# Quantised two-stage depthwise and pointwise convolution with ReLU and residual add

A Trainium2 kernel in raw Bass, and a series of changes to it. Each change is traced through the code, then its result is given.

The kernel makes five passes over a batch of images: the absolute maximum of `x`, the first depthwise convolution, the range of the first pointwise product, that product again with ReLU and the second depthwise convolution, and the last pointwise product with ReLU and the addition of `x`. The sync queue loads rings of chunks, ScalarE requantises, evacuates PSUM and stores, VectorE casts codes into padded bf16 images and gathers maxima, and TensorE runs the convolutions as matmuls with banded matrices. Between passes GpSimd reduces a maximum over partitions and VectorE derives the next scale; the integer results rest in the DRAM tensors `ints1` and `ints2`. Chunk buffers are views into one `arena`, reused by slot number. Ordering between queues comes from explicit semaphores with counted waits, many of which start from a `HEAD` constant so that the first uses of a slot pass freely.

## The inputs

The reference program's inputs, by name, type and shape:

~~~text
x: float32 [8, 128, 192, 192]
L0_conv_w1: float32 [128, 1, 3, 3]
L0_conv_b1: float32 [128]
L0_conv_p1: float32 [128, 128, 1, 1]
L0_conv_pb1: float32 [128]
L0_conv_w2: float32 [128, 1, 3, 3]
L0_conv_b2: float32 [128]
L0_conv_p2: float32 [128, 128, 1, 1]
L0_conv_pb2: float32 [128]
~~~

## The kernel

This version passes the check below.

~~~python
from contextlib import ExitStack
import concourse.bass as bass
from concourse import mybir
ALU = mybir.AluOpType
ACT = mybir.ActivationFunctionType
AX = mybir.AxisListType
F32 = mybir.dt.float32
BF16 = mybir.dt.bfloat16
I16 = mybir.dt.int16
RMAX = bass.bass_isa.ReduceOp.max
P = 128
NG = 2
ROWS_PER_CHUNK = 16
QMAX_ACT, QMAX_W = 127.0, 7.0
SCALE_FLOOR = 1e-8
CONV1, CONV2 = 0, 1
A_MID, B_MID, A_EDGE, B_EDGE = range(4)
EVEN, ODD, LOW, UP, IDENT = range(5)
def separable_convs(nc, x, dw_w, dw_b, pw_w, pw_b, masks, parity, out):
    NB, C, H, W = x.shape
    HC = C // NG
    NPOS = H // 2
    CH = ROWS_PER_CHUNK
    NCH = NPOS // CH
    CE = CH * W
    SE = CE // 2
    SP_ = CH // 2
    NSTEP = NCH * 2 * NG
    PITCH = W + 2
    IMG = (NPOS + 1) * PITCH + 4
    LEAD = 2
    NBANK = SE // 512
    PAIR = 2 * W
    assert C == P and HC * 2 == P and NCH * CH == NPOS and NBANK * 512 == SE and NCH % 6 == 0
    x_flat = x.rearrange("b c h w -> (b c h w)").rearrange("(n p f) -> n p f", p=P, f=CE)
    x_rp = x.rearrange("b (g c) (j r) w -> b g r c j w", g=NG, r=2)
    out_rp = out.rearrange("b (g c) (j r) w -> b g r c j w", g=NG, r=2)
    ints1 = nc.dram_tensor("ints1", (NB, P, NG, NPOS * W), I16, kind="Internal").ap()
    ints2 = nc.dram_tensor("ints2", (NB, P, NG, NPOS * W), I16, kind="Internal").ap()
    with ExitStack() as ctx:
        def sb(name, shape, dt):
            return ctx.enter_context(nc.sbuf_tensor(name, shape, dt))
        def sem(name):
            return ctx.enter_context(nc.semaphore(name))
        dww = sb("dww", [P, 2, NG, 9], F32)
        dwb = sb("dwb", [P, 2, NG], F32)
        pwb = sb("pwb", [P, 2, NG], F32)
        par = sb("par", [P, 2], F32)
        w_int = sb("w_int", [P, 2, NG, 9], I16)
        dwq = sb("dwq", [P, 2, NG, 9], F32)
        conv_mat = sb("conv_mat", [P, 2, NG, 3, 4, P], BF16)
        pw_mat = sb("pw_mat", [P, 2, NG, NG, P], BF16)
        col = sb("col", [P, 64], F32)
        ARENA = 45000
        arena = sb("arena", [P, ARENA], F32)
        def view(at, words, dt):
            assert at + words <= ARENA
            v = arena[:, at:at + words]
            return v if dt is F32 else v.bitcast(dt)
        IW = IMG // 2
        assert IMG % 2 == 0
        xring = [view(k * CE, CE, F32) for k in range(6)]
        at = 6 * CE
        xcode = [view(at + k * CE // 2, CE // 2, I16) for k in range(2)]
        at += CE
        stage1 = [view(at + k * CE // 2, CE // 2, I16) for k in range(3)]
        at += 3 * CE // 2
        acc1 = [[view(at + (2 * g + m) * CE // 2, CE // 2, I16) for m in range(2)] for g in range(NG)]
        at += 4 * CE // 2
        img1 = view(at, IW, BF16)
        at = 7 * CE
        mask_sb = view(at, 5 * P, F32).rearrange("p (k m) -> p k m", k=5)
        at += 5 * P
        pww = view(at, 4 * P, F32).rearrange("p (v g n) -> p v g n", v=2, g=NG)
        at += 4 * P
        pw_int = view(at, 2 * P, I16).rearrange("p (v g n) -> p v g n", v=2, g=NG)
        at += 2 * P
        pwq = view(at, 4 * P, F32).rearrange("p (v g n) -> p v g n", v=2, g=NG)
        at += 4 * P
        band = [view(at + k * P, P, F32) for k in range(2)]
        at += 2 * P
        pw_rows = view(at, 4 * P, BF16).rearrange("p (v o i n) -> p v o i n", v=2, o=NG, i=NG)
        at += 4 * P
        ident = view(at, P // 2, BF16)
        yint = [view(k * CE, CE, I16).rearrange("p (g n) -> p g n", g=NG) for k in range(3)]
        ycode3 = [view((3 + k) * CE, CE, BF16).rearrange("p (g n) -> p g n", g=NG) for k in range(2)]
        ycode4 = [view((2 + k) * CE, CE, BF16).rearrange("p (g n) -> p g n", g=NG) for k in range(2)]
        at = 4 * CE
        relu_int = [view(at + k * SE // 2, SE // 2, I16) for k in range(2)]
        at += SE
        stage2 = [[view(at + (2 * g + k) * CE // 2, CE // 2, I16) for k in range(2)] for g in range(NG)]
        at += 4 * CE // 2
        acc2 = [[view(at + (2 * g + m) * CE // 2, CE // 2, I16) for m in range(2)] for g in range(NG)]
        at += 4 * CE // 2
        img2 = [view(at + g * IW, IW, BF16) for g in range(NG)]
        ycode5 = [view((3 + k) * CE, CE, BF16).rearrange("p (g n) -> p g n", g=NG) for k in range(2)]
        xring5 = [view((5 + k) * CE, CE, F32) for k in range(4)]
        yout = [view((9 + k) * CE, CE, F32) for k in range(4)]
        def rows(img, first, count):
            return img[:, LEAD + first * PITCH:LEAD + (first + count) * PITCH].rearrange(
                "p (j w) -> p j w", w=PITCH)[:, :, 0:W]
        def shifted(img, first, count, kw):
            s = LEAD + first * PITCH + kw - 1
            return img[:, s:s + count * PITCH].rearrange("p (j w) -> p j w", w=PITCH)[:, :, 0:W]
        psum = ctx.enter_context(nc.psum_tensor("psum", [P, 8, 512], F32))
        used = [0]
        def cols(n):
            used[0] += n
            assert used[0] <= 64
            return col[:, used[0] - n:used[0]]
        xmax6, xmax_acc = cols(6), cols(6)
        part4, glob4 = cols(4), cols(4)
        wscale, winv = cols(4), cols(4)
        part, glob = cols(4), cols(4)
        ascale, ainv = cols(4), cols(4)
        comb = cols(4)
        requant = cols(4)
        rbias = cols(6)
        cand = cols(4)
        ymax = sb("ymax", [P, NSTEP], F32)
        ymax_acc = sb("ymax_acc", [P, NSTEP], F32)
        params_in = sem("params_in")
        dve_chain = sem("dve_chain")
        pool_chain = sem("pool_chain")
        w_part = sem("w_part")
        w_glob = sem("w_glob")
        w_codes = sem("w_codes")
        conv_mats = sem("conv_mats")
        pw_rows_ready = sem("pw_rows_ready")
        pw_turned = sem("pw_turned")
        pw_mats = sem("pw_mats")
        part_ready = sem("part_ready")
        glob_ready = sem("glob_ready")
        scale_ready = sem("scale_ready")
        p1_in = [sem(f"p1_in{k}") for k in range(6)]
        p1_reduced = sem("p1_reduced")
        p1_folded = sem("p1_folded")
        p2_clear = sem("p2_clear")
        p2_in = [sem(f"p2_in{k}") for k in range(6)]
        p2_quant = sem("p2_quant")
        p2_cast = sem("p2_cast")
        p2_wrap = sem("p2_wrap")
        p2_conv = sem("p2_conv")
        p2_evac = sem("p2_evac")
        p2_stats = sem("p2_stats")
        p2_stored = [sem(f"p2_stored{k}") for k in range(3)]
        p3_in = [sem(f"p3_in{k}") for k in range(3)]
        p3_quant = sem("p3_quant")
        p3_codes = sem("p3_codes")
        p3_pw = sem("p3_pw")
        p3_reduced = sem("p3_reduced")
        p3_folded = sem("p3_folded")
        p4_clear = sem("p4_clear")
        p4_in = [sem(f"p4_in{k}") for k in range(2)]
        p4_quant = sem("p4_quant")
        p4_codes = sem("p4_codes")
        p4_pw = sem("p4_pw")
        p4_relu = sem("p4_relu")
        p4_cast = sem("p4_cast")
        p4_wrap = sem("p4_wrap")
        p4_conv = sem("p4_conv")
        p4_evac = sem("p4_evac")
        p4_stats = sem("p4_stats")
        p4_stored = [[sem(f"p4_stored{g}{k}") for k in range(2)] for g in range(NG)]
        p5_in = [sem(f"p5_in{k}") for k in range(3)]
        p5_xin = [sem(f"p5_xin{k}") for k in range(4)]
        p5_quant = sem("p5_quant")
        p5_codes = sem("p5_codes")
        p5_pw = sem("p5_pw")
        p5_relu = sem("p5_relu")
        p5_sum = sem("p5_sum")
        p5_stored = [sem(f"p5_stored{k}") for k in range(4)]
        G2 = 2 * NCH
        HEAD2_CONV = G2
        HEAD2_EVAC = 2
        HEAD2_STATS = 3
        HEAD2_CAST = 2
        HEAD3_CODES = 3
        HEAD3_PW = 8
        HEAD3_RED = 2
        HEAD4_CODES = 2
        HEAD4_PW = 8
        HEAD4_CAST = 2
        HEAD4_CONV = 2 * NSTEP
        HEAD4_EVAC = 2
        HEAD4_STATS = 8
        HEAD5_CODES = 3
        HEAD5_PW = 8
        HEAD5_RELU = 2
        HEAD5_SUM = 8
        NX = NB * NG * NCH
        NC = NB * NCH
        NS = NB * NSTEP
        block = ctx.enter_context(nc.Block())
        @block.sync
        def _(sp):
            for dst, src in ((dww[:], dw_w), (dwb[:], dw_b), (pwb[:], pw_b), (par[:], parity),
                             (pww, pw_w), (mask_sb, masks)):
                sp.dma_start(dst, src).then_inc(params_in, 16)
            for k in range(6):
                sp.dma_start(xring[k], x_flat[k]).then_inc(p1_in[k], 16)
            with sp.Fori(1, NX // 6) as n:
                for k in range(6):
                    sp.wait_ge(p1_reduced, 6 * n + (k - 5))
                    sp.dma_start(xring[k], x_flat[6 * n + k]).then_inc(p1_in[k], 16)
            def load_x(ring, s, arrived, b, g, p0, count, at=0):
                for r in range(2):
                    sp.dma_start(ring[s][r:r + P - 1:2, at * W:(at + count) * W].rearrange("c (j w) -> c j w", w=W),
                                 x_rp[b, g, r, :, p0:p0 + count, :]).then_inc(arrived[s], 16)
            for k in range(NCH):
                sp.wait_ge(p1_reduced, NX - 5 + k)
                load_x(xring, k, p2_in, 0, 0, k * CH, CH)
            for k in range(NCH):
                sp.wait_ge(p2_quant, k + 1)
                load_x(xring, k, p2_in, 0, 1, k * CH, CH)
            with sp.Fori(1, NB) as b:
                for g in range(NG):
                    for k in range(NCH):
                        sp.wait_ge(p2_quant, 2 * NCH * b + ((g - 1) * NCH + k + 1))
                        load_x(xring, k, p2_in, b, g, k * CH, CH)
            for k in range(3):
                sp.wait_ge(p2_stored[k], 16 * (NX // 3))
            sp.wait_ge(p2_stats, HEAD2_STATS + NX)
            with sp.Fori(0, NB) as i:
                for c in range(NCH):
                    sp.wait_ge(p3_codes, NCH * i + (c + 1))
                    sp.dma_start(yint[c % 3], ints1[i, :, :, c * CE:(c + 1) * CE]).then_inc(p3_in[c % 3], 16)
            sp.wait_ge(p3_codes, HEAD3_CODES + NC)
            with sp.Fori(0, NB) as i:
                for c in range(NCH):
                    sp.wait_ge(p4_codes, NCH * i + (c + 1))
                    sp.dma_start(yint[c % 2], ints1[i, :, :, c * CE:(c + 1) * CE]).then_inc(p4_in[c % 2], 16)
            for g in range(NG):
                for k in range(2):
                    sp.wait_ge(p4_stored[g][k], 16 * (NC // 2))
            sp.wait_ge(p4_stats, HEAD4_STATS + 4 * NC)
            sp.wait_ge(p4_conv, HEAD4_CONV + 2 * NS)
            with sp.Fori(0, NB) as i:
                for c in range(NCH):
                    sp.wait_ge(p5_codes, NCH * i + (c + 1))
                    sp.dma_start(yint[c % 3], ints2[i, :, :, c * CE:(c + 1) * CE]).then_inc(p5_in[c % 3], 16)
                    for g in range(NG):
                        m = 2 * c + g
                        sp.wait_ge(p5_sum, 4 * NCH * i + (4 * c + g + 3))
                        n = min(CH, NPOS - 1 - c * CH)
                        load_x(xring5, m % 4, p5_xin, i, g, c * CH + 1, n)
                        if n < CH:
                            load_x(xring5, m % 4, p5_xin, i, g, 0, 1, at=n)
        @block.gpsimd
        def _(pool):
            done = [0]
            def link(ins):
                done[0] += 1
                ins.then_inc(pool_chain, 1)
                pool.wait_ge(pool_chain, done[0])
            pool.wait_ge(w_part, 1)
            nc.gpsimd.partition_all_reduce(glob4, part4, P, RMAX).then_inc(w_glob, 1)
            pool.wait_ge(w_codes, 1)
            diag = {A_MID: (IDENT, 0), B_MID: (IDENT, 2)}
            for v in range(2):
                diag[A_EDGE] = (EVEN if v == CONV1 else ODD, 0)
                diag[B_EDGE] = (ODD if v == CONV1 else EVEN, 2)
                for g in range(NG):
                    for kw in range(3):
                        for kind in (A_MID, B_MID, A_EDGE, B_EDGE):
                            mask, kh = diag[kind]
                            side = LOW if kh == 0 else UP
                            link(nc.gpsimd.tensor_scalar(band[0], mask_sb[:, mask, :],
                                                         dwq[:, v, g, 3 * kh + kw:3 * kh + kw + 1], None, ALU.mult))
                            link(nc.gpsimd.tensor_scalar(band[1], mask_sb[:, side, :],
                                                         dwq[:, v, g, 3 + kw:4 + kw], None, ALU.mult))
                            link(nc.gpsimd.tensor_tensor(conv_mat[:, v, g, kw, kind, :], band[0], band[1], ALU.add))
            pool.nop().then_inc(conv_mats, 1)
            for k in range(4):
                pool.wait_ge(part_ready, k + 1)
                nc.gpsimd.partition_all_reduce(glob[:, k:k + 1], part[:, k:k + 1], P, RMAX).then_inc(glob_ready, 1)
        @block.vector
        def _(dve):
            done = [0]
            def link(ins):
                done[0] += 1
                ins.then_inc(dve_chain, 1)
                dve.wait_ge(dve_chain, done[0])
            dve.wait_ge(params_in, 6 * 16)
            for v in range(2):
                nc.vector.tensor_reduce(part4[:, v:v + 1], dww[:, v], AX.XY, ALU.max, apply_absolute_value=True)
                last = nc.vector.tensor_reduce(part4[:, 2 + v:3 + v], pww[:, v], AX.XY, ALU.max,
                                               apply_absolute_value=True)
            last.then_inc(w_part, 1)
            nc.vector.memset(xmax_acc, 0.0)
            nc.vector.memset(ymax_acc[:], -3.0e38)
            nc.vector.tensor_copy(ident, mask_sb[:, IDENT, :])
            dve.wait_ge(w_glob, 1)
            link(nc.vector.tensor_scalar(wscale, glob4, 1.0 / QMAX_W, SCALE_FLOOR, ALU.mult, ALU.max))
            link(nc.vector.reciprocal(winv, wscale))
            for v in range(2):
                nc.vector.tensor_scalar(w_int[:, v], dww[:, v], winv[:, v:v + 1], None, ALU.mult)
                last = nc.vector.tensor_scalar(pw_int[:, v], pww[:, v], winv[:, 2 + v:3 + v], None, ALU.mult)
            link(last)
            nc.vector.tensor_scalar(dwq[:], w_int[:], QMAX_W, -QMAX_W - 1, ALU.min, ALU.max)
            link(nc.vector.tensor_scalar(pwq, pw_int, QMAX_W, -QMAX_W - 1, ALU.min, ALU.max))
            for v in range(2):
                for o in range(NG):
                    for i in range(NG):
                        pairs = pw_rows[:, v, o, i, :].rearrange("p (c s) -> p c s", s=2)
                        for s in range(2):
                            last = nc.vector.tensor_scalar(pairs[:, :, s], pwq[:, v, o, i * HC:(i + 1) * HC],
                                                           par[:, s:s + 1], None, ALU.mult)
            last.then_inc(w_codes, 1)
            def scales(k, factor_w, bias, n_bias):
                dve.wait_ge(glob_ready, k + 1)
                link(nc.vector.tensor_scalar(ascale[:, k:k + 1], glob[:, k:k + 1], 1.0 / QMAX_ACT, SCALE_FLOOR,
                                             ALU.mult, ALU.max))
                link(nc.vector.reciprocal(ainv[:, k:k + 1], ascale[:, k:k + 1]))
                if k:
                    link(nc.vector.tensor_scalar(requant[:, k:k + 1], comb[:, k - 1:k], ainv[:, k:k + 1], None, ALU.mult))
                    link(nc.vector.tensor_scalar(rbias[:, 2 * k - 2:2 * k], bias, ainv[:, k:k + 1], None, ALU.mult))
                nc.vector.tensor_scalar(comb[:, k:k + 1], ascale[:, k:k + 1], factor_w, None, ALU.mult).then_inc(scale_ready, 1)
            with dve.Fori(0, NX // 6) as n:
                for k in range(6):
                    dve.wait_ge(p1_in[k], 16 * n + 16)
                    if k == 0:
                        dve.wait_ge(p1_folded, n)
                    nc.vector.tensor_reduce(xmax6[:, k:k + 1], xring[k], AX.X, ALU.max,
                                            apply_absolute_value=True).then_inc(p1_reduced, 1)
                dve.wait_ge(p1_reduced, 6 * n + 6)
                nc.vector.tensor_tensor(xmax_acc, xmax_acc, xmax6, ALU.max).then_inc(p1_folded, 1)
            dve.wait_ge(p1_folded, NX // 6)
            nc.vector.tensor_reduce(part[:, 0:1], xmax_acc, AX.X, ALU.max).then_inc(part_ready, 1)
            dve.wait_ge(conv_mats, 1)
            dve.wait_ge(pw_turned, 1)
            nc.vector.memset(img1, 0.0)
            for g in range(NG):
                nc.vector.memset(acc1[g][0], -32768.0)
                last = nc.vector.memset(acc1[g][1], 32767.0)
            last.then_inc(p2_clear, 1)
            dve.wait_ge(p2_clear, 1)
            scales(0, wscale[:, 0:1], None, 0)
            dve.sem_inc(p2_stats, HEAD2_STATS)
            dve.sem_inc(p2_cast, HEAD2_CAST)
            def cast1(b, u):
                g, k = divmod(u, NCH)
                n = 2 * NCH * b + u
                dve.wait_ge(p2_quant, n + 1)
                dve.wait_ge(p2_conv, 2 * n + 2)
                if k == 0:
                    dve.wait_ge(p2_wrap, NG * b + g)
                nc.vector.tensor_copy(rows(img1, k * CH, CH),
                                      xcode[u % 2].rearrange("p (j w) -> p j w", w=W)).then_inc(p2_cast, 1)
                if k == NCH - 1:
                    dve.wait_ge(p2_cast, HEAD2_CAST + n + (2 - NCH))
                    nc.vector.tensor_copy(rows(img1, NPOS, 1), rows(img1, 0, 1)).then_inc(p2_wrap, 1)
            def stats1(b, u):
                g, n = u // NCH, 2 * NCH * b + u
                dve.wait_ge(p2_evac, 2 * n + 2 + HEAD2_EVAC)
                dve.wait_ge(p2_stats, n + HEAD2_STATS)
                nc.vector.tensor_tensor(acc1[g][0], acc1[g][0], stage1[u % 3], ALU.max)
                nc.vector.tensor_tensor(acc1[g][1], acc1[g][1], stage1[u % 3], ALU.min).then_inc(p2_stats, 1)
            AHEAD = 3
            U = NG * NCH
            for u in range(AHEAD):
                cast1(0, u)
            with dve.Fori(0, NB - 1) as b:
                for u in range(U):
                    stats1(b, u)
                    cast1(b + (u + AHEAD) // U, (u + AHEAD) % U)
            for u in range(U):
                stats1(NB - 1, u)
                if u + AHEAD < U:
                    cast1(NB - 1, u + AHEAD)
            def conv_max(k, acc, v, stats, total):
                dve.wait_ge(stats, total)
                for g in range(NG):
                    nc.vector.tensor_reduce(cand[:, 2 * g:2 * g + 1], acc[g][0], AX.X, ALU.max)
                    last = nc.vector.tensor_reduce(cand[:, 2 * g + 1:2 * g + 2], acc[g][1], AX.X, ALU.min)
                link(last)
                for g in range(NG):
                    last = nc.vector.tensor_scalar(cand[:, 2 * g:2 * g + 2], cand[:, 2 * g:2 * g + 2],
                                                   comb[:, k - 1:k], dwb[:, v, g:g + 1], ALU.mult, ALU.add)
                link(last)
                nc.vector.tensor_reduce(part[:, k:k + 1], cand, AX.X, ALU.max,
                                        apply_absolute_value=True).then_inc(part_ready, 1)
            conv_max(1, acc1, CONV1, p2_stats, HEAD2_STATS + NX)
            scales(1, wscale[:, 2:3], dwb[:, 0, :], NG)
            dve.sem_inc(p3_codes, HEAD3_CODES)
            dve.sem_inc(p3_reduced, HEAD3_RED)
            def codes3(i, c):
                n = NCH * i + c
                dve.wait_ge(p3_quant, n + 1)
                dve.wait_ge(p3_pw, 4 * n + (HEAD3_PW - 4))
                nc.vector.tensor_copy(ycode3[c % 2], yint[c % 3]).then_inc(p3_codes, 1)
            def reduce3(i, s):
                n = NSTEP * i + s
                dve.wait_ge(p3_pw, n + 1 + HEAD3_PW)
                nc.vector.tensor_reduce(ymax[:, s:s + 1], psum[:, NBANK * (s % 2):NBANK * (s % 2 + 1), :], AX.XY,
                                        ALU.max).then_inc(p3_reduced, 1)
            codes3(0, 0)
            with dve.Fori(0, NB - 1) as i:
                for s in range(NSTEP):
                    if s % 4 == 0:
                        codes3(i + (s // 4 + 1) // NCH, (s // 4 + 1) % NCH)
                    if s == 0:
                        dve.wait_ge(p3_folded, i)
                    reduce3(i, s)
                dve.wait_ge(p3_reduced, NSTEP * i + (NSTEP + HEAD3_RED))
                nc.vector.tensor_tensor(ymax_acc[:], ymax_acc[:], ymax[:], ALU.max).then_inc(p3_folded, 1)
            dve.wait_ge(p3_folded, NB - 1)
            for s in range(NSTEP):
                if s % 4 == 0 and s // 4 + 1 < NCH:
                    codes3(NB - 1, s // 4 + 1)
                reduce3(NB - 1, s)
            dve.wait_ge(p3_reduced, NS + HEAD3_RED)
            link(nc.vector.tensor_tensor(ymax_acc[:], ymax_acc[:], ymax[:], ALU.max))
            by_half = ymax_acc[:].rearrange("p (q g) -> p g q", g=NG)
            link(nc.vector.tensor_reduce(cand[:, 0:2], by_half, AX.X, ALU.max))
            for g in range(NG):
                last = nc.vector.tensor_scalar(cand[:, g:g + 1], cand[:, g:g + 1], comb[:, 1:2], pwb[:, 0, g:g + 1],
                                               ALU.mult, ALU.add)
            link(last)
            link(nc.vector.tensor_scalar(cand[:, 0:2], cand[:, 0:2], 0.0, None, ALU.max))
            nc.vector.tensor_reduce(part[:, 2:3], cand[:, 0:2], AX.X, ALU.max).then_inc(part_ready, 1)
            for g in range(NG):
                nc.vector.memset(img2[g], 0.0)
                nc.vector.memset(acc2[g][0], -32768.0)
                last = nc.vector.memset(acc2[g][1], 32767.0)
            last.then_inc(p4_clear, 1)
            dve.wait_ge(p4_clear, 1)
            scales(2, wscale[:, 1:2], pwb[:, 0, :], NG)
            dve.sem_inc(p4_codes, HEAD4_CODES)
            dve.sem_inc(p4_cast, HEAD4_CAST)
            dve.sem_inc(p4_stats, HEAD4_STATS)
            def y_codes(i, s, arrived, slots, quanted, codes, pw, head_pw, out_codes, k):
                c, part_ = divmod(s, 4)
                n = NCH * i + c
                slot = yint[c % slots]
                if part_ == 0:
                    dve.wait_ge(arrived[c % slots], 16 * (NCH // slots) * i + 16 * (c // slots + 1))
                if part_ < 2:
                    nc.vector.tensor_scalar(slot[:, part_, :], slot[:, part_, :], requant[:, k:k + 1],
                                            rbias[:, 2 * k - 2 + part_:2 * k - 1 + part_], ALU.mult,
                                            ALU.add).then_inc(quanted, 1)
                if part_ == 2:
                    dve.wait_ge(quanted, 2 * n + 2)
                    dve.wait_ge(pw, 4 * n + (head_pw - 4))
                    nc.vector.tensor_copy(out_codes[c % 2], slot).then_inc(codes, 1)
            def cast2(i, s):
                q, g = divmod(s, NG)
                n = NSTEP * i + s
                dve.wait_ge(p4_relu, n + 1)
                dve.wait_ge(p4_conv, 2 * n + 2)
                if q == 0:
                    dve.wait_ge(p4_wrap, NG * i)
                nc.vector.tensor_copy(rows(img2[g], q * SP_, SP_),
                                      relu_int[s % 2].rearrange("p (j w) -> p j w", w=W)).then_inc(p4_cast, 1)
                if s >= NSTEP - NG:
                    dve.wait_ge(p4_cast, HEAD4_CAST + n + (3 - NSTEP))
                    nc.vector.tensor_copy(rows(img2[g], NPOS, 1), rows(img2[g], 0, 1)).then_inc(p4_wrap, 1)
            def stats2(i, t):
                c, j = divmod(t, 4)
                g, m = divmod(j, 2)
                n = NCH * i + c
                dve.wait_ge(p4_evac, 8 * n + (HEAD4_EVAC + 2 * (2 + g) + 2))
                dve.wait_ge(p4_stats, 4 * n + (j - 3 + HEAD4_STATS))
                nc.vector.tensor_tensor(acc2[g][m], acc2[g][m], stage2[g][c % 2],
                                        ALU.min if m else ALU.max).then_inc(p4_stats, 1)
            def dve_step4(i, s, start=False, rest=False):
                if not rest:
                    y_codes(i, s, p4_in, 2, p4_quant, p4_codes, p4_pw, HEAD4_PW, ycode4, 1)
                for lag, work in ((4, cast2), (10, stats2)):
                    if s - lag >= NSTEP:
                        continue
                    if s >= lag:
                        work(i, s - lag)
                    elif not start:
                        work(i - 1, s - lag + NSTEP)
            for s in range(NSTEP):
                dve_step4(0, s, start=True)
            with dve.Fori(1, NB) as i:
                for s in range(NSTEP):
                    dve_step4(i, s)
            for s in range(NSTEP, NSTEP + 10):
                dve_step4(NB - 1, s, rest=True)
            conv_max(3, acc2, CONV2, p4_stats, HEAD4_STATS + 4 * NC)
            scales(3, wscale[:, 3:4], dwb[:, 1, :], NG)
            dve.sem_inc(p5_codes, HEAD5_CODES)
            dve.sem_inc(p5_sum, HEAD5_SUM)
            def add_x(i, s):
                c, j = divmod(s, 4)
                h, g = divmod(j, 2)
                m = 2 * c + g
                if h == 0:
                    per_image = 16 * (2 * (2 * NCH // 4) + (2 if m % 4 >= 2 else 0))
                    here = 16 * (2 * (m // 4 + 1) + (2 if c == NCH - 1 else 0))
                    dve.wait_ge(p5_xin[m % 4], per_image * i + here)
                dve.wait_ge(p5_relu, NSTEP * i + (s + 1 + HEAD5_RELU))
                part_ = slice(h * SE, (h + 1) * SE)
                nc.vector.tensor_tensor(yout[m % 4][:, part_], yout[m % 4][:, part_], xring5[m % 4][:, part_],
                                        ALU.add).then_inc(p5_sum, 1)
            def dve_step5(i, s, start=False, rest=False):
                if not rest:
                    y_codes(i, s, p5_in, 3, p5_quant, p5_codes, p5_pw, HEAD5_PW, ycode5, 3)
                if 0 <= s - 5 < NSTEP:
                    add_x(i, s - 5)
                elif s < 5 and not start:
                    add_x(i - 1, s - 5 + NSTEP)
            for s in range(NSTEP):
                dve_step5(0, s, start=True)
            with dve.Fori(1, NB) as i:
                for s in range(NSTEP):
                    dve_step5(i, s)
            for s in range(NSTEP, NSTEP + 5):
                dve_step5(NB - 1, s, rest=True)
        @block.scalar
        def _(act):
            act.wait_ge(pw_turned, 1)
            nc.scalar.activation(pw_mat[:].rearrange("p v o i n -> p (v o i n)"),
                                 psum[:, 0:2, :].rearrange("p k n -> p (k n)"), ACT.Copy).then_inc(pw_mats, 1)
            act.wait_ge(scale_ready, 1)
            act.sem_inc(p2_evac, HEAD2_EVAC)
            def quant1(b, u):
                k = u % NCH
                act.wait_ge(p2_in[k], 64 * b + 32 * (u // NCH + 1))
                act.wait_ge(p2_cast, 2 * NCH * b + u + (HEAD2_CAST - 1))
                nc.scalar.activation(xcode[u % 2], xring[k], ACT.Copy, scale=ainv[:, 0:1]).then_inc(p2_quant, 1)
            def evac1(b, u):
                n = 2 * NCH * b + u
                act.wait_ge(p2_stored[u % 3], 16 * (2 * NCH // 3) * b + 16 * (u // 3))
                act.wait_ge(p2_stats, n + 1)
                for h in range(2):
                    act.wait_ge(p2_conv, 2 * n + (h + 1 + HEAD2_CONV))
                    nc.scalar.activation(stage1[u % 3][:, h * SE:(h + 1) * SE].rearrange("p (k n) -> p k n", n=PAIR),
                                         psum[:, 4 * h:4 * h + 4, 0:PAIR], ACT.Copy).then_inc(p2_evac, 1)
            def store1(b, u):
                g, k = divmod(u, NCH)
                act.wait_ge(p2_evac, 2 * (2 * NCH * b + u) + (2 + HEAD2_EVAC))
                act.dma_start(ints1[b, :, g, k * CE:(k + 1) * CE], stage1[u % 3]).then_inc(p2_stored[u % 3], 16)
            AHEAD = 3
            U = NG * NCH
            for u in range(AHEAD):
                quant1(0, u)
            with act.Fori(0, NB - 1) as b:
                for u in range(U):
                    evac1(b, u)
                    quant1(b + (u + AHEAD) // U, (u + AHEAD) % U)
                    store1(b, u)
            for u in range(U):
                evac1(NB - 1, u)
                if u + AHEAD < U:
                    quant1(NB - 1, u + AHEAD)
                store1(NB - 1, u)
            act.wait_ge(scale_ready, 2)
            with act.Fori(0, NB) as i:
                for c in range(NCH):
                    act.wait_ge(p3_in[c % 3], 16 * (NCH // 3) * i + 16 * (c // 3 + 1))
                    for g in range(NG):
                        last = nc.scalar.activation(yint[c % 3][:, g, :], yint[c % 3][:, g, :], ACT.Identity,
                                                    bias=rbias[:, g:g + 1], scale=requant[:, 1:2])
                    last.then_inc(p3_quant, 1)
            act.wait_ge(scale_ready, 3)
            act.sem_inc(p4_evac, HEAD4_EVAC)
            def relu4(i, s):
                n = NSTEP * i + s
                act.wait_ge(p4_pw, n + 1 + HEAD4_PW)
                act.wait_ge(p4_cast, n + 1)
                nc.scalar.activation(relu_int[s % 2].rearrange("p (k n) -> p k n", n=512), psum[:, 0:NBANK, :],
                                     ACT.Relu, bias=rbias[:, 2 + s % NG:3 + s % NG],
                                     scale=requant[:, 2:3]).then_inc(p4_relu, 1)
            def evac4(i, t):
                q, g = divmod(t, NG)
                c, h = divmod(q, 2)
                n = NSTEP * i + t
                if h == 0:
                    act.wait_ge(p4_stored[g][c % 2], 16 * (NCH // 2) * i + 16 * (c // 2))
                    act.wait_ge(p4_stats, 4 * NCH * i + (4 * c + 2 * g + 2))
                for hh in range(2):
                    act.wait_ge(p4_conv, 2 * n + (hh + 1 + HEAD4_CONV))
                    a = h * SE + hh * 2 * PAIR
                    nc.scalar.activation(stage2[g][c % 2][:, a:a + 2 * PAIR].rearrange("p (k n) -> p k n", n=PAIR),
                                         psum[:, NBANK + 2 * hh:NBANK + 2 * hh + 2, 0:PAIR],
                                         ACT.Copy).then_inc(p4_evac, 1)
            def store4(i, t):
                q, g = divmod(t, NG)
                c, h = divmod(q, 2)
                if h == 1:
                    act.wait_ge(p4_evac, 2 * NSTEP * i + (2 * t + 2 + HEAD4_EVAC))
                    act.dma_start(ints2[i, :, g, c * CE:(c + 1) * CE], stage2[g][c % 2]).then_inc(p4_stored[g][c % 2], 16)
            def act_step4(i, s, start=False, rest=False):
                if not rest:
                    relu4(i, s)
                for lag, work in ((4, store4), (3, evac4)):
                    if s - lag >= NSTEP:
                        continue
                    if s >= lag:
                        work(i, s - lag)
                    elif not start:
                        work(i - 1, s - lag + NSTEP)
            for s in range(NSTEP):
                act_step4(0, s, start=True)
            with act.Fori(1, NB) as i:
                for s in range(NSTEP):
                    act_step4(i, s)
            for s in range(NSTEP, NSTEP + 4):
                act_step4(NB - 1, s, rest=True)
            act.wait_ge(scale_ready, 4)
            act.sem_inc(p5_relu, HEAD5_RELU)
            def relu5(i, s):
                c, j = divmod(s, 4)
                h, g = divmod(j, 2)
                m = 2 * c + g
                if h == 0:
                    per_image = 16 * (2 * (2 * NCH // 4) + (2 if m % 4 >= 2 else 0))
                    act.wait_ge(p5_stored[m % 4], per_image * i + 32 * (m // 4))
                act.wait_ge(p5_pw, NSTEP * i + (s + 1 + HEAD5_PW))
                nc.scalar.activation(yout[m % 4][:, h * SE:(h + 1) * SE].rearrange("p (k n) -> p k n", n=512),
                                     psum[:, NBANK * (s % 2):NBANK * (s % 2 + 1), :], ACT.Relu,
                                     bias=pwb[:, 1, g:g + 1], scale=comb[:, 3:4]).then_inc(p5_relu, 1)
            def store5(i, s):
                c, j = divmod(s, 4)
                h, g = divmod(j, 2)
                if h == 0:
                    return
                m = 2 * c + g
                act.wait_ge(p5_sum, NSTEP * i + (s + 1 + HEAD5_SUM))
                n = min(CH, NPOS - 1 - c * CH)
                for a, p0, count in ((0, c * CH + 1, n), (n, 0, CH - n)):
                    for r in range(2):
                        if count:
                            act.dma_start(out_rp[i, g, r, :, p0:p0 + count, :],
                                          yout[m % 4][r:r + P - 1:2, a * W:(a + count) * W].rearrange(
                                              "c (j w) -> c j w", w=W)).then_inc(p5_stored[m % 4], 16)
            LAG5 = 2
            def act_step5(i, s, start=False, rest=False):
                if not rest:
                    relu5(i, s)
                if 0 <= s - LAG5 < NSTEP:
                    store5(i, s - LAG5)
                elif s < LAG5 and not start:
                    store5(i - 1, s - LAG5 + NSTEP)
            for s in range(NSTEP):
                act_step5(0, s, start=True)
            with act.Fori(1, NB) as i:
                for s in range(NSTEP):
                    act_step5(i, s)
            for s in range(NSTEP, NSTEP + LAG5):
                act_step5(NB - 1, s, rest=True)
            for k in range(4):
                act.wait_ge(p5_stored[k], NB * 16 * (2 * (2 * NCH // 4) + (2 if k >= 2 else 0)))
        @block.tensor
        def _(pe):
            pe.wait_ge(w_codes, 1)
            for v in range(2):
                for o in range(NG):
                    for i in range(NG):
                        a = (o * NG + i) * P
                        last = nc.tensor.matmul(psum[:, v, a:a + P], pw_rows[:, v, o, i, :], ident,
                                                start=True, stop=True)
            last.then_inc(pw_turned, 1)
            pe.wait_ge(conv_mats, 1)
            pe.wait_ge(pw_mats, 1)
            def depthwise(v, g, img, pos, dst):
                if pos + 2 < NPOS:
                    pieces = [(pos, 2, A_MID, B_MID)]
                elif v == CONV1:
                    pieces = [(pos, 1, A_MID, B_MID), (pos + 1, 1, A_EDGE, B_EDGE)]
                else:
                    pieces = [(pos, 1, A_MID, B_EDGE), (pos + 1, 1, A_EDGE, B_MID)]
                for p0, count, kind_a, kind_b in pieces:
                    at_ = (p0 - pos) * W
                    o = dst[:, at_:at_ + count * W].rearrange("p (j w) -> p j w", w=W)
                    for kw in range(3):
                        nc.tensor.matmul(o, conv_mat[:, v, g, kw, kind_a, :], shifted(img, p0, count, kw),
                                         start=(kw == 0), stop=False)
                        last = nc.tensor.matmul(o, conv_mat[:, v, g, kw, kind_b, :], shifted(img, p0 + 1, count, kw),
                                                start=False, stop=(kw == 2))
                return last
            def pointwise(v, s, codes, bank):
                c, j = divmod(s, 4)
                h, o = divmod(j, 2)
                for k in range(NBANK):
                    a = h * SE + 512 * k
                    for i in range(NG):
                        last = nc.tensor.matmul(psum[:, bank + k, :], pw_mat[:, v, o, i, :], codes[c % 2][:, i, a:a + 512],
                                                start=(i == 0), stop=(i == NG - 1))
                return last
            pe.sem_inc(p2_conv, HEAD2_CONV)
            with pe.Fori(0, NB) as b:
                for u in range(NG * NCH):
                    g, k = divmod(u, NCH)
                    for h in range(2):
                        if h == 0:
                            pe.wait_ge(p2_cast, 2 * NCH * b + (u + 1 + HEAD2_CAST))
                        elif k < NCH - 1:
                            pe.wait_ge(p2_cast, 2 * NCH * b + (u + 2 + HEAD2_CAST))
                        else:
                            pe.wait_ge(p2_wrap, NG * b + (g + 1))
                        pe.wait_ge(p2_evac, 4 * NCH * b + (2 * u + h + 1))
                        for t in range(4):
                            last = depthwise(CONV1, g, img1, k * CH + h * SP_ + 2 * t, psum[:, 4 * h + t, 0:PAIR])
                        last.then_inc(p2_conv, 1)
            pe.sem_inc(p3_pw, HEAD3_PW)
            pe.wait_ge(p2_evac, 2 * NX + HEAD2_EVAC)
            with pe.Fori(0, NB) as i:
                for s in range(NSTEP):
                    if s % 4 == 0:
                        pe.wait_ge(p3_codes, NCH * i + (s // 4 + 1 + HEAD3_CODES))
                    pe.wait_ge(p3_reduced, NSTEP * i + (s + 1))
                    pointwise(0, s, ycode3, NBANK * (s % 2)).then_inc(p3_pw, 1)
            pe.sem_inc(p4_pw, HEAD4_PW)
            pe.sem_inc(p4_conv, HEAD4_CONV)
            pe.wait_ge(p3_reduced, NS + HEAD3_RED)
            def pw4(i, s):
                if s % 4 == 0:
                    pe.wait_ge(p4_codes, NCH * i + (s // 4 + 1 + HEAD4_CODES))
                pe.wait_ge(p4_relu, NSTEP * i + s)
                pointwise(0, s, ycode4, 0).then_inc(p4_pw, 1)
            def conv4(i, t):
                q, g = divmod(t, NG)
                if q < 2 * NCH - 1:
                    pe.wait_ge(p4_cast, NSTEP * i + (t + 3 + HEAD4_CAST))
                else:
                    pe.wait_ge(p4_wrap, NG * i + (g + 1))
                for hh in range(2):
                    pe.wait_ge(p4_evac, 2 * NSTEP * i + (2 * t + hh + 1))
                    for t2 in range(2):
                        last = depthwise(CONV2, g, img2[g], q * SP_ + 4 * hh + 2 * t2,
                                         psum[:, NBANK + 2 * hh + t2, 0:PAIR])
                    last.then_inc(p4_conv, 1)
            for s in range(NSTEP):
                pw4(0, s)
                if s >= 3:
                    conv4(0, s - 3)
            with pe.Fori(1, NB) as i:
                for s in range(NSTEP):
                    pw4(i, s)
                    if s >= 3:
                        conv4(i, s - 3)
                    else:
                        conv4(i - 1, s - 3 + NSTEP)
            for s in range(3):
                conv4(NB - 1, s - 3 + NSTEP)
            pe.sem_inc(p5_pw, HEAD5_PW)
            pe.wait_ge(p4_evac, 2 * NS + HEAD4_EVAC)
            with pe.Fori(0, NB) as i:
                for s in range(NSTEP):
                    if s % 4 == 0:
                        pe.wait_ge(p5_codes, NCH * i + (s // 4 + 1 + HEAD5_CODES))
                    pe.wait_ge(p5_relu, NSTEP * i + (s + 1))
                    pointwise(1, s, ycode5, NBANK * (s % 2)).then_inc(p5_pw, 1)
def kernel(x, L0_conv_w1, L0_conv_b1, L0_conv_p1, L0_conv_pb1, L0_conv_w2, L0_conv_b2, L0_conv_p2, L0_conv_pb2):
    import numpy as np
    import concourse.bacc as bacc
    from concourse import mybir as _mybir
    from concourse.bass_utils import run_bass_kernel_spmd
    def by_pair(a):
        a = np.asarray(a)
        return np.repeat(np.swapaxes(a.reshape((2, 64) + a.shape[1:]), 0, 1), 2, axis=0)
    m = np.arange(128)
    p = m[:, None]
    same = p == m
    masks = np.stack([same & (p % 2 == 0), same & (p % 2 == 1), (p % 2 == 1) & (m == p - 1),
                      (p % 2 == 0) & (m == p + 1), same], axis=1).astype(np.float32)
    parity = np.stack([m % 2 == 0, m % 2 == 1], axis=1).astype(np.float32)
    arrays = {
        "x": np.ascontiguousarray(np.asarray(x)),
        "dw_w": np.stack([by_pair(np.asarray(w).reshape(128, 9)) for w in (L0_conv_w1, L0_conv_w2)], axis=1),
        "dw_b": np.stack([by_pair(b) for b in (L0_conv_b1, L0_conv_b2)], axis=1),
        "pw_w": np.stack([by_pair(np.asarray(w).reshape(128, 128)) for w in (L0_conv_p1, L0_conv_p2)], axis=1),
        "pw_b": np.stack([by_pair(b) for b in (L0_conv_pb1, L0_conv_pb2)], axis=1),
        "masks": masks,
        "parity": parity,
    }
    arrays = {k: np.ascontiguousarray(v) for k, v in arrays.items()}
    nc = bacc.Bacc("TRN2", target_bir_lowering=False, num_devices=1)
    aps = {k: nc.dram_tensor(k, v.shape, _mybir.dt.from_np(v.dtype), kind="ExternalInput").ap() for k, v in arrays.items()}
    out = nc.dram_tensor("out", arrays["x"].shape, _mybir.dt.float32, kind="ExternalOutput").ap()
    separable_convs(nc, *(aps[k] for k in ("x", "dw_w", "dw_b", "pw_w", "pw_b", "masks", "parity")), out)
    r = run_bass_kernel_spmd(nc, [arrays], core_ids=[0])
    return r.results[0]["out"]
~~~

## The check

Each version is built for the chip and then run in the instruction-level simulator with its race detector on. The run must end, and the outputs must be finite and agree with the reference within bounds. A version can fail by a data race (a PSUM bank conflict among them), a semaphore race, a deadlock, NaN or inf, wrong values, a read of memory that it has not written, or a refusal by the build. The simulator fills memory that was never written with NaN and refuses most reads of bytes that still belong to an earlier tile.

## Change 1, to the kernel above

~~~diff
--- before.py
+++ after.py
@@ -171,7 +171,10 @@
         p5_sum = sem("p5_sum")
         p5_stored = [sem(f"p5_stored{k}") for k in range(4)]
         G2 = 2 * NCH
+        HEAD1_FOLDED = 1
         HEAD2_CONV = G2
+        HEAD2_STORED = 16
+        HEAD3_FOLDED = 1
         HEAD2_EVAC = 2
         HEAD2_STATS = 3
         HEAD2_CAST = 2
@@ -219,7 +222,7 @@
                         sp.wait_ge(p2_quant, 2 * NCH * b + ((g - 1) * NCH + k + 1))
                         load_x(xring, k, p2_in, b, g, k * CH, CH)
             for k in range(3):
-                sp.wait_ge(p2_stored[k], 16 * (NX // 3))
+                sp.wait_ge(p2_stored[k], 16 * (NX // 3) + HEAD2_STORED)
             sp.wait_ge(p2_stats, HEAD2_STATS + NX)
             with sp.Fori(0, NB) as i:
                 for c in range(NCH):
@@ -316,16 +319,17 @@
                     link(nc.vector.tensor_scalar(requant[:, k:k + 1], comb[:, k - 1:k], ainv[:, k:k + 1], None, ALU.mult))
                     link(nc.vector.tensor_scalar(rbias[:, 2 * k - 2:2 * k], bias, ainv[:, k:k + 1], None, ALU.mult))
                 nc.vector.tensor_scalar(comb[:, k:k + 1], ascale[:, k:k + 1], factor_w, None, ALU.mult).then_inc(scale_ready, 1)
+            dve.sem_inc(p1_folded, HEAD1_FOLDED)
             with dve.Fori(0, NX // 6) as n:
                 for k in range(6):
                     dve.wait_ge(p1_in[k], 16 * n + 16)
                     if k == 0:
-                        dve.wait_ge(p1_folded, n)
+                        dve.wait_ge(p1_folded, n + HEAD1_FOLDED)
                     nc.vector.tensor_reduce(xmax6[:, k:k + 1], xring[k], AX.X, ALU.max,
                                             apply_absolute_value=True).then_inc(p1_reduced, 1)
                 dve.wait_ge(p1_reduced, 6 * n + 6)
                 nc.vector.tensor_tensor(xmax_acc, xmax_acc, xmax6, ALU.max).then_inc(p1_folded, 1)
-            dve.wait_ge(p1_folded, NX // 6)
+            dve.wait_ge(p1_folded, NX // 6 + HEAD1_FOLDED)
             nc.vector.tensor_reduce(part[:, 0:1], xmax_acc, AX.X, ALU.max).then_inc(part_ready, 1)
             dve.wait_ge(conv_mats, 1)
             dve.wait_ge(pw_turned, 1)
@@ -384,6 +388,7 @@
             scales(1, wscale[:, 2:3], dwb[:, 0, :], NG)
             dve.sem_inc(p3_codes, HEAD3_CODES)
             dve.sem_inc(p3_reduced, HEAD3_RED)
+            dve.sem_inc(p3_folded, HEAD3_FOLDED)
             def codes3(i, c):
                 n = NCH * i + c
                 dve.wait_ge(p3_quant, n + 1)
@@ -404,7 +409,7 @@
                     reduce3(i, s)
                 dve.wait_ge(p3_reduced, NSTEP * i + (NSTEP + HEAD3_RED))
                 nc.vector.tensor_tensor(ymax_acc[:], ymax_acc[:], ymax[:], ALU.max).then_inc(p3_folded, 1)
-            dve.wait_ge(p3_folded, NB - 1)
+            dve.wait_ge(p3_folded, NB - 1 + HEAD3_FOLDED)
             for s in range(NSTEP):
                 if s % 4 == 0 and s // 4 + 1 < NCH:
                     codes3(NB - 1, s // 4 + 1)
@@ -517,6 +522,8 @@
                                  psum[:, 0:2, :].rearrange("p k n -> p (k n)"), ACT.Copy).then_inc(pw_mats, 1)
             act.wait_ge(scale_ready, 1)
             act.sem_inc(p2_evac, HEAD2_EVAC)
+            for k in range(3):
+                act.sem_inc(p2_stored[k], HEAD2_STORED)
             def quant1(b, u):
                 k = u % NCH
                 act.wait_ge(p2_in[k], 64 * b + 32 * (u // NCH + 1))
@@ -524,7 +531,7 @@
                 nc.scalar.activation(xcode[u % 2], xring[k], ACT.Copy, scale=ainv[:, 0:1]).then_inc(p2_quant, 1)
             def evac1(b, u):
                 n = 2 * NCH * b + u
-                act.wait_ge(p2_stored[u % 3], 16 * (2 * NCH // 3) * b + 16 * (u // 3))
+                act.wait_ge(p2_stored[u % 3], 16 * (2 * NCH // 3) * b + (16 * (u // 3) + HEAD2_STORED))
                 act.wait_ge(p2_stats, n + 1)
                 for h in range(2):
                     act.wait_ge(p2_conv, 2 * n + (h + 1 + HEAD2_CONV))
~~~

The change gives `p1_folded`, `p2_stored` and `p3_folded` a starting increment and adds the matching constants to several of the waits on them. Two things are to be checked: whether the `p3_folded` wait at `s == 0` keeps `reduce3` from overwriting `ymax` until the previous image's fold has completed, and whether `evac1` rewrites a `stage1` slot only after that slot's earlier store has landed.

The fold `nc.vector.tensor_tensor(ymax_acc[:], ymax_acc[:], ymax[:], ALU.max)` reads all of `ymax` and adds one to `p3_folded` per image. The new `dve.sem_inc(p3_folded, HEAD3_FOLDED)` starts that count at 1, yet the wait at `s == 0` is still `dve.wait_ge(p3_folded, i)`. At `i = 1` the threshold is 1, which is met before any fold completes. `reduce3(1, 0)` then writes `ymax[:, 0:1]`. Its wait on `p3_pw` follows TensorE, which waits for reductions and never for a fold. The fold's own `p3_reduced` wait covers only image 0's reductions. The Trainium skill's VectorE page says an instruction that is not held can start before its predecessor has drained, so queue position does not replace the wait.

`p2_stored[k]` starts at 16 and each `store1` adds 16. Before `evac1(b, u)` the slot `u % 3` has had `(2 * NCH // 3) * b + u // 3` stores; the wait asks for 16 times that plus `HEAD2_STORED`, so every earlier store has landed. The unordered write of `ymax` against the fold's read remains.

Verdict: it fails with a data race.

Result: the version failed with a data race.

~~~text
RaceCondition: Single-core race (core 0)
WRITE(ymax) without proper synchronization with prior op READ(ymax) which is DVE instruction #500, but this WRITE is only synchronized with DVE instructions through #499.
Prior Instruction I-1582 : DVE TensorTensor wait:S[p3_reduced]>=R[DVE_tmp_1540] out=[dt.float32@ymax_acc_set:[[24, 128], [1, 24]]] in=[dt.float32@ymax_acc_set:[[24, 128], [1, 24]], dt.float32@ymax_set:[[24, 128], [1, 24]]] op=AluOpType.max  update:S[p3_folded]++1
Current Instruction I-1439 : DVE TensorReduce wait:S[p3_pw]>=R[DVE_tmp_1436] out=[dt.float32@ymax_set:[[24, 128], [1, 1]]] in=[dt.float32@psum_set:[[4096, 128], [512, 3], [1, 512]]] op=AluOpType.max axis=AxisListType.XY  update:S[p3_reduced]++1
~~~

## Change 2, to the kernel above

~~~diff
--- before.py
+++ after.py
@@ -27,7 +27,7 @@
     SP_ = CH // 2
     NSTEP = NCH * 2 * NG
     PITCH = W + 2
-    IMG = (NPOS + 1) * PITCH + 4
+    IMG = (NPOS + 1) * PITCH + 2
     LEAD = 2
     NBANK = SE // 512
     PAIR = 2 * W
@@ -134,7 +134,6 @@
         scale_ready = sem("scale_ready")
         p1_in = [sem(f"p1_in{k}") for k in range(6)]
         p1_reduced = sem("p1_reduced")
-        p1_folded = sem("p1_folded")
         p2_clear = sem("p2_clear")
         p2_in = [sem(f"p2_in{k}") for k in range(6)]
         p2_quant = sem("p2_quant")
@@ -149,7 +148,6 @@
         p3_codes = sem("p3_codes")
         p3_pw = sem("p3_pw")
         p3_reduced = sem("p3_reduced")
-        p3_folded = sem("p3_folded")
         p4_clear = sem("p4_clear")
         p4_in = [sem(f"p4_in{k}") for k in range(2)]
         p4_quant = sem("p4_quant")
@@ -241,7 +239,7 @@
                     sp.dma_start(yint[c % 3], ints2[i, :, :, c * CE:(c + 1) * CE]).then_inc(p5_in[c % 3], 16)
                     for g in range(NG):
                         m = 2 * c + g
-                        sp.wait_ge(p5_sum, 4 * NCH * i + (4 * c + g + 3))
+                        sp.wait_ge(p5_sum, 4 * NCH * i + (2 * m + 2))
                         n = min(CH, NPOS - 1 - c * CH)
                         load_x(xring5, m % 4, p5_xin, i, g, c * CH + 1, n)
                         if n < CH:
@@ -320,12 +318,12 @@
                 for k in range(6):
                     dve.wait_ge(p1_in[k], 16 * n + 16)
                     if k == 0:
-                        dve.wait_ge(p1_folded, n)
+                        dve.wait_ge(p1_reduced, 6 * n)
                     nc.vector.tensor_reduce(xmax6[:, k:k + 1], xring[k], AX.X, ALU.max,
                                             apply_absolute_value=True).then_inc(p1_reduced, 1)
                 dve.wait_ge(p1_reduced, 6 * n + 6)
-                nc.vector.tensor_tensor(xmax_acc, xmax_acc, xmax6, ALU.max).then_inc(p1_folded, 1)
-            dve.wait_ge(p1_folded, NX // 6)
+                nc.vector.tensor_tensor(xmax_acc, xmax_acc, xmax6, ALU.max)
+            nc.vector.drain()
             nc.vector.tensor_reduce(part[:, 0:1], xmax_acc, AX.X, ALU.max).then_inc(part_ready, 1)
             dve.wait_ge(conv_mats, 1)
             dve.wait_ge(pw_turned, 1)
@@ -343,8 +341,6 @@
                 n = 2 * NCH * b + u
                 dve.wait_ge(p2_quant, n + 1)
                 dve.wait_ge(p2_conv, 2 * n + 2)
-                if k == 0:
-                    dve.wait_ge(p2_wrap, NG * b + g)
                 nc.vector.tensor_copy(rows(img1, k * CH, CH),
                                       xcode[u % 2].rearrange("p (j w) -> p j w", w=W)).then_inc(p2_cast, 1)
                 if k == NCH - 1:
@@ -400,11 +396,11 @@
                     if s % 4 == 0:
                         codes3(i + (s // 4 + 1) // NCH, (s // 4 + 1) % NCH)
                     if s == 0:
-                        dve.wait_ge(p3_folded, i)
+                        dve.wait_ge(p3_reduced, NSTEP * i + HEAD3_RED)
                     reduce3(i, s)
                 dve.wait_ge(p3_reduced, NSTEP * i + (NSTEP + HEAD3_RED))
-                nc.vector.tensor_tensor(ymax_acc[:], ymax_acc[:], ymax[:], ALU.max).then_inc(p3_folded, 1)
-            dve.wait_ge(p3_folded, NB - 1)
+                nc.vector.tensor_tensor(ymax_acc[:], ymax_acc[:], ymax[:], ALU.max)
+                nc.vector.drain()
             for s in range(NSTEP):
                 if s % 4 == 0 and s // 4 + 1 < NCH:
                     codes3(NB - 1, s // 4 + 1)
@@ -448,8 +444,6 @@
                 n = NSTEP * i + s
                 dve.wait_ge(p4_relu, n + 1)
                 dve.wait_ge(p4_conv, 2 * n + 2)
-                if q == 0:
-                    dve.wait_ge(p4_wrap, NG * i)
                 nc.vector.tensor_copy(rows(img2[g], q * SP_, SP_),
                                       relu_int[s % 2].rearrange("p (j w) -> p j w", w=W)).then_inc(p4_cast, 1)
                 if s >= NSTEP - NG:
~~~

The change shortens `IMG` by two, recounts the `p5_sum` wait before `load_x`, and replaces the fold semaphores and two `p2_wrap`/`p4_wrap` waits with other waits, drains or program order. Two things are to be checked: whether every slice `shifted` takes lies inside the image, and whether the `p5_sum` wait covers the last `add_x` read of the `xring5` slot for both values of `g`.

`shifted` starts at `LEAD + first * PITCH + kw - 1` and takes `count * PITCH` columns, so with `LEAD = 2` it ends at (first + count) * PITCH + kw + 1. The image view now has (NPOS + 1) * PITCH + 2 columns. Two-row pieces end no later than row NPOS - 1 and fit. At `pos = NPOS - 2` the piece `(pos + 1, 1, A_EDGE, B_EDGE)` makes its `kind_b` operand start at row NPOS with count 1. For `kw` 0 and 1 its end fits; for `kw = 2` it is (NPOS + 1) * PITCH + 3, one column past the view. Even if it were cut to the view instead of refused, the slice would hold PITCH - 1 columns, which `rearrange` cannot split into a row of `PITCH`.

`p5_sum` starts at 8 and gains one per `add_x`. The last reader of the slot for `m` is step 4(c - 2) + 2 + g, which brings the count to 4c + g + 3. The new threshold is 4c + 2g + 2: equal at `g = 1`, one short at `g = 0`, where `load_x` can overwrite a half still being read. That second fault needs a run; the slice is taken during the build, which stops first.

Verdict: the build refuses it.

Result: the version was refused by the build.

~~~text
IndexError: slice (Some(18627), Some(18821), None) for dimension 1 is out of range [0, 18820] for [128, 18820]
  line 642, in separable_convs: @block.tensor
  line 692, in _: last = depthwise(CONV1, g, img1, k * CH + h * SP_ + 2 * t, psum[:, 4 * h + t, 0:PAIR])
  line 667, in depthwise: last = nc.tensor.matmul(o, conv_mat[:, v, g, kw, kind_b, :], shifted(img, p0 + 1, count, kw),
  line 104, in shifted: return img[:, s:s + count * PITCH].rearrange("p (j w) -> p j w", w=PITCH)[:, :, 0:W]
~~~

## Change 3, to the kernel above

~~~diff
--- before.py
+++ after.py
@@ -400,11 +400,11 @@
                     if s % 4 == 0:
                         codes3(i + (s // 4 + 1) // NCH, (s // 4 + 1) % NCH)
                     if s == 0:
-                        dve.wait_ge(p3_folded, i)
+                        dve.wait_ge(p3_reduced, NSTEP * i + HEAD3_RED)
                     reduce3(i, s)
                 dve.wait_ge(p3_reduced, NSTEP * i + (NSTEP + HEAD3_RED))
-                nc.vector.tensor_tensor(ymax_acc[:], ymax_acc[:], ymax[:], ALU.max).then_inc(p3_folded, 1)
-            dve.wait_ge(p3_folded, NB - 1)
+                nc.vector.tensor_tensor(ymax_acc[:], ymax_acc[:], ymax[:], ALU.max)
+                nc.vector.drain()
             for s in range(NSTEP):
                 if s % 4 == 0 and s // 4 + 1 < NCH:
                     codes3(NB - 1, s // 4 + 1)
~~~

The change drops `p3_folded` from the third pass, waits on `p3_reduced` at the start of each image instead, and puts a vector drain after each fold. Two things are to be checked: whether the fold has finished reading `ymax` before the next image's `reduce3` writes it, and whether each fold's write of `ymax_acc` is complete before the next fold reads it, including the one after the loop.

The fold reads `ymax`, and `nc.vector.drain()` stands directly after it inside the `Fori` body, so all NB - 1 trips execute it. Every later write of `ymax`, by the next trip's `reduce3` or by the loop after it, is behind that drain on the VectorE queue. The Trainium skill's PSUM page says a drain waits for the engine to go fully idle, so the fold's reads are over first. The new wait asks for `NSTEP * i + HEAD3_RED`, the very count the previous trip's fold already waited for; at `i = 0` it is the starting 2. It neither orders more nor blocks.

Each fold reads `ymax_acc` as the previous fold wrote it, with a drain between the two. Its `ymax` input is complete because `p3_reduced` must reach `NSTEP * i + (NSTEP + HEAD3_RED)`, all NSTEP reductions of that image. The last trip's drain precedes image NB - 1, whose fold waits for `NS + HEAD3_RED` and is itself linked. No remaining line waits on `p3_folded`, so losing its increments strands no queue.

Verdict: it passes the check.

Result: the version passed the check.

## Change 4, to the kernel above

~~~diff
--- before.py
+++ after.py
@@ -171,7 +171,10 @@
         p5_sum = sem("p5_sum")
         p5_stored = [sem(f"p5_stored{k}") for k in range(4)]
         G2 = 2 * NCH
+        HEAD1_FOLDED = 1
         HEAD2_CONV = G2
+        HEAD2_STORED = 16
+        HEAD3_FOLDED = 1
         HEAD2_EVAC = 2
         HEAD2_STATS = 3
         HEAD2_CAST = 2
@@ -219,7 +222,7 @@
                         sp.wait_ge(p2_quant, 2 * NCH * b + ((g - 1) * NCH + k + 1))
                         load_x(xring, k, p2_in, b, g, k * CH, CH)
             for k in range(3):
-                sp.wait_ge(p2_stored[k], 16 * (NX // 3))
+                sp.wait_ge(p2_stored[k], 16 * (NX // 3) + HEAD2_STORED)
             sp.wait_ge(p2_stats, HEAD2_STATS + NX)
             with sp.Fori(0, NB) as i:
                 for c in range(NCH):
@@ -316,16 +319,17 @@
                     link(nc.vector.tensor_scalar(requant[:, k:k + 1], comb[:, k - 1:k], ainv[:, k:k + 1], None, ALU.mult))
                     link(nc.vector.tensor_scalar(rbias[:, 2 * k - 2:2 * k], bias, ainv[:, k:k + 1], None, ALU.mult))
                 nc.vector.tensor_scalar(comb[:, k:k + 1], ascale[:, k:k + 1], factor_w, None, ALU.mult).then_inc(scale_ready, 1)
+            dve.sem_inc(p1_folded, HEAD1_FOLDED)
             with dve.Fori(0, NX // 6) as n:
                 for k in range(6):
                     dve.wait_ge(p1_in[k], 16 * n + 16)
                     if k == 0:
-                        dve.wait_ge(p1_folded, n)
+                        dve.wait_ge(p1_folded, n + HEAD1_FOLDED)
                     nc.vector.tensor_reduce(xmax6[:, k:k + 1], xring[k], AX.X, ALU.max,
                                             apply_absolute_value=True).then_inc(p1_reduced, 1)
                 dve.wait_ge(p1_reduced, 6 * n + 6)
                 nc.vector.tensor_tensor(xmax_acc, xmax_acc, xmax6, ALU.max).then_inc(p1_folded, 1)
-            dve.wait_ge(p1_folded, NX // 6)
+            dve.wait_ge(p1_folded, NX // 6 + HEAD1_FOLDED)
             nc.vector.tensor_reduce(part[:, 0:1], xmax_acc, AX.X, ALU.max).then_inc(part_ready, 1)
             dve.wait_ge(conv_mats, 1)
             dve.wait_ge(pw_turned, 1)
@@ -384,6 +388,7 @@
             scales(1, wscale[:, 2:3], dwb[:, 0, :], NG)
             dve.sem_inc(p3_codes, HEAD3_CODES)
             dve.sem_inc(p3_reduced, HEAD3_RED)
+            dve.sem_inc(p3_folded, HEAD3_FOLDED)
             def codes3(i, c):
                 n = NCH * i + c
                 dve.wait_ge(p3_quant, n + 1)
@@ -400,11 +405,11 @@
                     if s % 4 == 0:
                         codes3(i + (s // 4 + 1) // NCH, (s // 4 + 1) % NCH)
                     if s == 0:
-                        dve.wait_ge(p3_folded, i)
+                        dve.wait_ge(p3_folded, i + HEAD3_FOLDED)
                     reduce3(i, s)
                 dve.wait_ge(p3_reduced, NSTEP * i + (NSTEP + HEAD3_RED))
                 nc.vector.tensor_tensor(ymax_acc[:], ymax_acc[:], ymax[:], ALU.max).then_inc(p3_folded, 1)
-            dve.wait_ge(p3_folded, NB - 1)
+            dve.wait_ge(p3_folded, NB - 1 + HEAD3_FOLDED)
             for s in range(NSTEP):
                 if s % 4 == 0 and s // 4 + 1 < NCH:
                     codes3(NB - 1, s // 4 + 1)
@@ -517,6 +522,8 @@
                                  psum[:, 0:2, :].rearrange("p k n -> p (k n)"), ACT.Copy).then_inc(pw_mats, 1)
             act.wait_ge(scale_ready, 1)
             act.sem_inc(p2_evac, HEAD2_EVAC)
+            for k in range(3):
+                act.sem_inc(p2_stored[k], HEAD2_STORED)
             def quant1(b, u):
                 k = u % NCH
                 act.wait_ge(p2_in[k], 64 * b + 32 * (u // NCH + 1))
@@ -524,7 +531,7 @@
                 nc.scalar.activation(xcode[u % 2], xring[k], ACT.Copy, scale=ainv[:, 0:1]).then_inc(p2_quant, 1)
             def evac1(b, u):
                 n = 2 * NCH * b + u
-                act.wait_ge(p2_stored[u % 3], 16 * (2 * NCH // 3) * b + 16 * (u // 3))
+                act.wait_ge(p2_stored[u % 3], 16 * (2 * NCH // 3) * b + (16 * (u // 3) + HEAD2_STORED))
                 act.wait_ge(p2_stats, n + 1)
                 for h in range(2):
                     act.wait_ge(p2_conv, 2 * n + (h + 1 + HEAD2_CONV))
~~~

The change starts `p1_folded`, `p2_stored` and `p3_folded` at nonzero counts through `sem_inc` and adds the same constants to waits on them. Two things are to be checked: whether every wait on these three semaphores carries exactly the count its semaphore was started with, and whether `p2_stored` can take 16 from the scalar queue before the DMAs of `store1` increment it.

`p1_folded` is started at 1 and its two waits ask for `n + HEAD1_FOLDED` and `NX // 6 + HEAD1_FOLDED`. `p3_folded` is started at 1 and its waits ask for `i + HEAD3_FOLDED` and `NB - 1 + HEAD3_FOLDED`. Each `p2_stored[k]` is started at 16, and both its waits, in `evac1` and on the sync queue, add `HEAD2_STORED`. All six thresholds rise by exactly the start, so each still needs the same number of folds or stores.

The scalar queue issues `act.sem_inc(p2_stored[k], HEAD2_STORED)` ahead of any `evac1`. For `u` 0 to 2 in image 0, `evac1` waits for 0 + 16, which only that increment can supply, and `store1` waits through `p2_evac` for that evacuation. The 16 is therefore present before the slot's first DMA. The Trainium skill's DMA page lists a zero count at first DMA use among its rules; this version departs from that rule for the scalar queue's stores, with the 16 counted in every threshold. Each slot has one store in flight, so 16 times the earlier stores plus 16 is reached only when all of them have landed.

Verdict: it passes the check.

Result: the version passed the check.
